# A change to a kernel

A Trainium2 kernel in raw Bass. Each change is traced through the code before it is run; then its result is given, and at the end why.

## The inputs

The reference program's inputs, by name, type and shape:

~~~text
x: float32 [50000, 160]
src: int32 [50000]
dst: int32 [50000]
edge_attr_10: float32 [50000, 10]
edge_attr_4: float32 [50000, 4]
edge_attr_8: float32 [50000, 8]
node_vec1: float32 [50000, 1]
L0_gnn_W1_s: float32 [64, 64]
L0_gnn_W1_v: float32 [32, 32]
L0_gnn_fc_w1: float32 [8, 64]
L0_gnn_fc_b1: float32 [64]
L0_gnn_fc_w2: float32 [64, 192]
L0_gnn_fc_b2: float32 [192]
L0_gnn_W2_s: float32 [96, 96]
L0_gnn_W2_v: float32 [96, 32]
L0_gnn_Wsc_s: float32 [64, 96]
L0_gnn_Wsc_v: float32 [32, 32]
L1_gnn_W_si0: float32 [64, 64]
L1_gnn_W_si1: float32 [32, 32]
L1_gnn_W_l1_0: float32 [64, 64]
L1_gnn_W_l1_1: float32 [32, 32]
L1_gnn_W_l2_00: float32 [64, 64]
L1_gnn_W_l2_10: float32 [32, 64]
L1_gnn_W_l2_01: float32 [64, 32]
L1_gnn_W_l2_11: float32 [32, 32]
L1_gnn_W_fc1: float32 [10, 100]
L1_gnn_W_fc2: float32 [100, 192]
~~~

## The kernel

This version passes the check below. Parts that the changes do not touch are left out, as marked.

~~~python
from contextlib import ExitStack
import numpy as np
import concourse.bass as bass
from concourse import mybir
F32 = mybir.dt.float32
I32 = mybir.dt.int32
BF16 = mybir.dt.bfloat16
ALU = mybir.AluOpType
ACT = mybir.ActivationFunctionType
AX = mybir.AxisListType
N = 50000
E = 50000
P = 128
MUL0, MUL1 = 64, 32
VEC = 3 * MUL1
D = MUL0 + VEC
SW = MUL0 + MUL1
# ... lines 18 to 20 left out
NT = 100
TILES = N // NT
PAIR = 2
NB = TILES // PAIR
RING = 8
ROW = 392
EP = P * ROW
CHUNKS = EP // P
REC = 6
LISTED = 512
TC = LISTED // P
EPS = 1e-5
PARTS = 3
HALF = P // PAIR
# ... lines 35 to 37 left out
HN = PARTS_X * NT
AHEAD, BEHIND = 3, 9
# ... lines 40 to 45 stand in the diff
    def __init__(self, n, m, uses, slot, half, tiles, serial):
        self.n, self.m, self.uses, self.slot, self.half, self.tiles, self.serial = n, m, uses, slot, half, tiles, serial
    def freed(self, depth):
        return self.n if self.serial else self.n - depth + 1
# ... lines 50 to 55 left out
def run_steps(step, count, begin=0):
# ... lines 57 to 65 left out
def hold(eng, sem, count):
    if isinstance(count, int) and count <= 0:
        return
    eng.wait_ge(sem, count)
def wait_apart(eng, sem, count, passed):
    if isinstance(count, int) and count <= 0:
        return
# ... lines 73 to 83 stand in the diff
            return ctx.enter_context(nc.sbuf_tensor(name, shape, dt))
        def ps(name, shape, dt=F32):
            return ctx.enter_context(nc.psum_tensor(name, shape, dt))
        def sem(name):
            return ctx.enter_context(nc.semaphore(name))
        ident = sb("ident", [P, P])
        iota_n = sb("iota_n", [P, PAIR, NT])
        neghalf = sb("neghalf", [P, 2 * PAIR])
# ... lines 92 to 97 stand in the diff
        win = sb("win", [P, S1, PAIR, REC], I32)
        starts = sb("starts", [TC, P], I32)
        tile_i = sb("tile_i", [P, TC], I32)
        bound = sb("bound", [P, 2 * TC])
        full = sb("full", [P, 2 * TC])
        low = sb("low", [P, 2 * TC])
        steps = sb("steps", [P, CHUNKS])
        ones = sb("ones", [P, P])
# ... lines 106 to 116 stand in the diff
        st = sb("st", [P, 2, 2, PAIR, 6])
        mv = sb("mv", [P, 2, 2, PAIR, 2])
# ... lines 119 to 128 left out
        ev = sb("ev", [P, S1, PAIR, 2, D])
# ... lines 130 to 135 left out
        pw = sb("pw", [P, PAIR, MUL0])
        qv = sb("qv", [P, PAIR, 3, MUL1])
        tv = sb("tv", [P, 2, PAIR, MUL1])
        msg = sb("msg", [P, 2, PAIR, 4, SW])
# ... lines 140 to 145 left out
        a_sb = sb("a_sb", [NT, TILES])
        long_a = sb("long_a", [NT, 1])
        hT_ps = ps("hT_ps", [P, PAIR, 512])
        xw_ps = ps("xw_ps", [P, PAIR, 512])
        agg_ps = ps("agg_ps", [P, PAIR, 512])
# ... lines 151 to 158 stand in the diff
    ident, iota_n, neghalf, zeros = v["ident"], v["iota_n"], v["neghalf"], v["zeros"]
    xn, xg, ee_sb, b2_parts, one_rows = v["xn"], v["xg"], v["ee_sb"], v["b2_parts"], v["one_rows"]
    dst_rows, dst_next, row_last = v["dst_rows"], v["dst_next"], v["row_last"]
    ee, ee_parts, fc1_parts = v["ee"], v["ee_parts"], v["fc1_parts"]
    long_tab, starts, agg_ps = v["long_tab"], v["starts"], v["agg_ps"]
    nf = ee[0].shape[0]
    e_buf = v["ev"][:, :, :, :, :].rearrange("p s j k c -> p (s j k c)")[:, 0:nf * ROW].rearrange("p (f r) -> p f r", r=ROW)
    e_parts = (v["hT"][:, :, :].rearrange("p s c -> p (s c)")[:, 0:PARTS * nf * ROW // 2].bitcast(BF16)
               .rearrange("p (g r) -> p g r", r=ROW))
    tile_i, bound, full, low, steps, ones, upper = (v[k] for k in ("tile_i", "bound", "full", "low", "steps", "ones", "upper"))
    iv = sb("iv", [P, 4 * P], I32)
    step_i = sb("step_i", [P, CHUNKS], I32)
    last_i = sb("last_i", [P, P], I32)
# ... lines 172 to 178 stand in the diff
    dflt = sb("dflt", [LISTED // 32, 32, 4], I32)
    w_parts = sb("w_parts", [nf + 1, PARTS, wts["fc1_0"].shape[1]], BF16)
# ... lines 181 to 191 stand in the diff
    s_w = sem("s_w")
    s_vec = v["s_vec"]
# ... lines 194 to 200 left out
    with nc.Block() as block:
        @block.sync
        def _(sp):
            sp.dma_start(last_i[:, :], row_last.partition_broadcast(P)).then_inc(s_last, 16)
            sp.dma_start(e_buf[:, :, :], ee[0].rearrange("f (p r) -> p f r", p=P)).then_inc(s_ee, 16)
            sp.dma_start(d_i[:, 0, :], dst_rows).then_inc(s_order, 16)
            sp.dma_start(d_i[:, 1, :], dst_next).then_inc(s_order, 16)
            for name in w:
                sp.dma_start(w[name][:, :], wts[name]).then_inc(s_w, 16)
            sp.dma_start(v["a_sb"][:, :], v["node_a"]).then_inc(s_w, 16)
            sp.wait_ge(s_iota, 5)
# ... lines 212 to 226 stand in the diff
                    hold(act, s_rest, 2 * (g - 1) + k + 1)
                    act.copy(e_parts[:, g * nf + k * nf // 2:g * nf + (k + 1) * nf // 2, :], e_buf[:, eh[k], :]).then_inc(s_cast, 1)
            act.wait_ge(s_wparts, 1)
            for g in range(PARTS):
                for i in range(PARTS):
                    at = (g * PARTS + i) * nf
                    act.dma_start(fc1_parts[at:at + nf, :], w_parts[0:nf, g, :]).then_inc(s_stack, 16)
                at = PARTS * PARTS * nf + g
                act.dma_start(fc1_parts[at:at + 1, :], w_parts[nf:nf + 1, g, :]).then_inc(s_stack, 16)
                for j in range(PAIR):
                    act.dma_start(b2_parts[j * HALF + g:j * HALF + g + 1, :], b_parts[:, g, :]).then_inc(s_stack, 16)
        @block.gpsimd
        def _(pool):
            pool.iota(tile_i[:, :], pattern=[[P, TC]], base=0, channel_multiplier=1).then_inc(s_iota, 1)
            pool.memset(one_rows[:, :], 1.0).then_inc(s_ones, 1)
# ... lines 242 to 257 left out
        def _(dve):
            def link(ins):
                count[0] += 1
                ins.then_inc(s_vec, 1)
                dve.wait_ge(s_vec, count[0])
# ... lines 263 to 300 left out
            ins.then_inc(s_wparts, 1)
# ... lines 302 to 304 left out
            for name, scale in (*((f"out{k}_0", agg0) for k in range(BLOCKS)), *((f"out{k}_1", agg1) for k in range(BLOCKS)),
                                ("fc1_1", 1 / np.sqrt(10.0))):
                dve.tensor_scalar(w[name][:, :], w[name][:, :], float(scale), None, ALU.mult)
            for name, scale in (("fc2_0", 1.0), ("fc2_1", np.sqrt(2.0) / np.sqrt(100.0))):
                ins = dve.tensor_scalar(w[name][:, :], w[name][:, :], float(scale), None, ALU.mult)
# ... lines 310 to 315 stand in the diff
                link(dve.tensor_scalar(scr[:, k % 2, :], found_i[:, k, :], bound[:, k:k + 1], 0.0, ALU.is_lt, ALU.add,
                                       accum_out=part[:, k:k + 1]))
            link(dve.scalar_tensor_tensor(out=low[:, :], in0=full[:, :], scalar=float(ROW), in1=part[:, :],
# ... lines 319 to 321 left out
            dve.tensor_scalar(low[:, :], low[:, :], ok[:, 0:1], None, ALU.mult).then_inc(s_to_pe, 1)
# ... lines 323 to 325 left out
        def _(pe):
            pe.wait_ge(s_to_pe, 1)
# ... lines 328 to 333 stand in the diff
        self.tile_i, self.bound, self.low, self.steps, self.ones, self.upper, self.ok = (
            v[k] for k in ("tile_i", "bound", "low", "steps", "ones", "upper", "ok"))
        self.scr = sb("scr_long", [P, CHUNKS])
        self.num = sb("num", [P, TC])
        self.chunks = sb("chunks", [P, TC])
        self.flag = sb("flag", [P, TC])
        self.pos = sb("pos", [P, TC])
        self.run = sb("run", [P, TC + 1])
        self.rec = sb("rec", [P, TC, 4])
        self.rec_i = sb("rec_i", [P, TC, 4], I32)
        self.pos_i = sb("pos_i", [P, TC], I32)
        self.tot_i = sb("tot_i", [P, 1], I32)
        self.s_list = v["s_list"]
        self.s_vec, self.links, self.s_to_pe, self.s_from_pe = v["s_vec"], v["links"], v["s_to_pe"], v["s_from_pe"]
        self.s_rec = sem("s_rec")
        self.s_scat = sem("s_scat")
        self.s_table = sem("s_table")
        self.table = v["ev"][P - 1:P].rearrange("p s j k c -> p (s j k c)")[:, 0:4 * LISTED + 1].bitcast(I32)
    def vector(self, dve):
        count = self.links
        def link(ins):
            count[0] += 1
            ins.then_inc(self.s_vec, 1)
            dve.wait_ge(self.s_vec, count[0])
        low, num, chunks, flag, pos, run, rec, bound, ok = self.low, self.num, self.chunks, self.flag, self.pos, self.run, self.rec, self.bound, self.ok
        link(dve.tensor_tensor(num[:, :], low[:, TC:2 * TC], low[:, 0:TC], ALU.subtract))
        for k in range(TC):
            link(dve.tensor_scalar(self.scr[:, :], self.steps[:, :], num[:, k:k + 1], 0.0, ALU.is_lt, ALU.add,
                                   accum_out=chunks[:, k:k + 1]))
        link(dve.tensor_scalar(chunks[:, :], chunks[:, :], -float(CHUNKS), ok[:, 0:1], ALU.add, ALU.mult))
        link(dve.tensor_scalar(chunks[:, :], chunks[:, :], float(CHUNKS), None, ALU.add))
        link(dve.tensor_scalar(flag[:, :], chunks[:, :], 1.5, None, ALU.is_gt))
        link(dve.tensor_scalar(pos[:, :], bound[:, 0:TC], float(N) - 0.5, None, ALU.is_lt))
        dve.tensor_tensor(flag[:, :], flag[:, :], pos[:, :], ALU.mult).then_inc(self.s_to_pe, 1)
        dve.wait_ge(self.s_from_pe, 3)
        link(dve.memset(run[:, 0:1], 0.0))
        for k in range(TC):
            link(dve.tensor_tensor(run[:, k + 1:k + 2], run[:, k:k + 1], self.agg_ps[:, 1, P + k:P + k + 1], ALU.add))
        link(dve.tensor_tensor(pos[:, :], run[:, 0:TC], self.agg_ps[:, 1, 0:TC], ALU.add))
        link(dve.tensor_scalar(pos[:, :], pos[:, :], -2.0 * LISTED, None, ALU.add))
        link(dve.tensor_tensor(pos[:, :], pos[:, :], flag[:, :], ALU.mult))
        link(dve.tensor_scalar(pos[:, :], pos[:, :], 2.0 * LISTED, None, ALU.add))
        dve.tensor_copy(self.pos_i[:, :], pos[:, :])
        link(dve.tensor_scalar(run[:, TC:TC + 1], run[:, TC:TC + 1], 1.0, None, ALU.max))
        dve.tensor_copy(self.tot_i[:, :], run[:, TC:TC + 1])
        dve.tensor_copy(rec[:, :, 0], self.tile_i[:, :])
        dve.tensor_copy(rec[:, :, 1], low[:, 0:TC])
        dve.tensor_copy(rec[:, :, 2], chunks[:, :])
        link(dve.tensor_copy(rec[:, :, 3], bound[:, 0:TC]))
        dve.tensor_copy(self.rec_i[:, :, :], rec[:, :, :]).then_inc(self.s_rec, 1)
# ... lines 384 to 387 left out
    def sync(self, sp):
        sp.wait_ge(self.s_rec, 1)
        sp.dma_start(self.long_num, self.tot_i[0:1, :]).then_inc(self.s_list, 16)
# ... lines 391 to 396 left out
    def copy_list(self, sp):
        sp.wait_ge(self.s_list, 32)
        sp.wait_ge(self.s_scat, 16 * TC)
        sp.dma_start(self.table[:, 0:4 * LISTED], self.long_tab.rearrange("a b -> (a b)").unsqueeze(0)).then_inc(self.s_table, 16)
        sp.dma_start(self.table[:, 4 * LISTED:4 * LISTED + 1], self.long_num).then_inc(self.s_table, 16)
    def count(self, eng):
        eng.wait_ge(self.s_table, 32)
# ... lines 404 to 406 left out
def one_layer(nc, ctx, layer, node_rows, edge_rows, new_dram, v):
    first = layer == 0
    w = {k[:-1]: t for k, t in v["w"].items() if k.endswith(str(layer))}
    ident, iota_n, neghalf, zeros = v["ident"], v["iota_n"], v["neghalf"], v["zeros"]
    win, starts, ee_sb, xg, xn, xo = v["win"], v["starts"], v["ee_sb"], v["xg"], v["xn"], v["xo"]
    st, mv, ve, rs, nmr, he, hn, she = v["st"], v["mv"], v["ve"], v["rs"], v["nmr"], v["he"], v["hn"], v["she"]
    hT, hid, xw_sb, pw, qv, tv, msg = v["hT"], v["hid"], v["xw_sb"], v["pw"], v["qv"], v["tv"], v["msg"]
# ... lines 414 to 420 stand in the diff
    if first:
        hid_ps = out_ps[:, 0, 2 * SW:2 * SW + P]
        w_ps = xw_ps[:, :, 0:xw]
    else:
        hid_ps = xw_ps[:, 1, 0:PAIR * P].rearrange("p (j e) -> p j e", j=PAIR)
        w_ps = xw_ps[:, 0, 0:PAIR * WN].rearrange("p (j c) -> p j c", j=PAIR)
# ... lines 427 to 437 stand in the diff
    long_tiles = v["long_tiles"]
    outw = SW if first else MUL0
    def sem(name):
        return ctx.enter_context(nc.semaphore(f"{name}{layer}"))
    def sem_first(name):
        return sem(name) if first else None
    win_in = v["win_sems"][layer]
    xn_in = [sem(f"xn_in{k}_") for k in range(S1)]
    xg_in = [sem(f"xg_in{k}_") for k in range(S1)]
    stored = [sem(f"stored{k}_") for k in range(S1)]
# ... lines 448 to 473 left out
    pw_ready = sem("pw_ready")
# ... lines 475 to 480 stand in the diff
    sel_ready = sem("sel_ready")
    agg_done = sem("agg_done")
# ... lines 483 to 487 left out
    rows_ready = sem("rows_ready")
# ... lines 489 to 494 left out
    def harmonics(t):
        return she[:, t.slot, 0:t.tiles, :] if first else win[:, t.slot, 0:t.tiles, 2:REC].bitcast(F32)
    def rows_of(dram, t):
        return dram[bass.ds(t.n * (PAIR * NT), PAIR * NT), :].rearrange("(j p) c -> p j c", p=NT)
    def in_parts(row):
        return row.rearrange("p (c m) -> p c m", c=PARTS_X)
    def wait_hT(eng, done, t, behind):
        eng.wait_ge(done, t.n + 1 if t.serial else min(t.n + behind + 1, NB))
    def second_pass(eng, n_long, load, chunk, finish):
        q = eng.alloc_register(f"chunks_before{layer}")
        eng.reg_mov(q, 0)
        with eng.Fori(0, n_long) as f:
            n_chunks = long_tiles.field(eng, f, 2, 1, CHUNKS)
            record = load(f)
# ... lines 509 to 512 left out
            done = eng.snap(q, min_val=1, max_val=TILES * CHUNKS)
            finish(Turn(done + (NB - 1), f + NB, done - 1, RING, 0, 1, True), record, f)
    def store_rows(eng, t):
# ... lines 516 to 531 stand in the diff
                if first:
                    hold(sp, she_ready, t.freed(RING))
# ... lines 534 to 539 stand in the diff
                if (u := T(LIST_AT)) and first and u.n == 0:
                    long_tiles.sync(sp)
                if (u := T(LIST_AT)) and first and u.n == LIST_AT:
                    long_tiles.copy_list(sp)
                if t:
# ... lines 545 to 550 left out
                        load_tile(t, j, first_edge[j])
                    if first:
# ... lines 553 to 562 stand in the diff
            n_long = run_steps(step, lambda: long_tiles.count(sp), -AHEAD if first else 0)
            edge = sp.alloc_register(f"edge{layer}")
            def load(f):
                tile = long_tiles.field(sp, f, 0, 0, TILES - 1)
                start = long_tiles.field(sp, f, 1, 0, EP - P)
                sp.reg_mov(edge, start)
# ... lines 569 to 576 stand in the diff
                sp.wait_ge(agg_done, t.n)
                load_waits(t)
                load_tile(t, 0, sp.snap(edge, min_val=0, max_val=EP - P))
                sp.reg_add(edge, edge, P)
                if first:
                    sp.dma_start(xn[0:NT, t.slot, 0, 0:D], node_rows[bass.ds(tile * NT, NT), :]).then_inc(xn_in[t.slot], 16)
            def finish(t, record, f):
                for k in range(RING):
                    sp.wait_ge(stored[k], per_store * len(range(k, NB, RING)))
                sp.wait_ge(ev_ready if first else rows_ready, t.m * PAIR + PAIR if first else t.m + 1)
# ... lines 587 to 604 stand in the diff
            def gather(t):
                wait_apart(pool, win_in[t.slot], (t.uses + 1) * (32 * t.tiles), passed)
                wait_apart(pool, he_ready if first else msg_ready, t.freed(RING), passed)
# ... lines 608 to 628 left out
            def step(T):
# ... lines 630 to 647 left out
        def _(dve):
# ... lines 649 to 664 left out
            def edge_h(t):
# ... lines 666 to 670 left out
                dve.tensor_tensor(he[:, t.half, :, 0:b, :], xg[:, t.slot, 0:b, :].rearrange(parts, c=PARTS_X), mean,
                                  ALU.subtract).then_inc(he_ready, 1)
            def residual(t):
# ... lines 674 to 677 left out
                parts = "p j (c m) -> p j c m"
                dve.tensor_tensor(xo[0:NT, t.slot, 0:b, :].rearrange(parts, c=PARTS_X), xn[0:NT, t.slot, 0:b, :].rearrange(parts, c=PARTS_X),
# ... lines 680 to 686 stand in the diff
                                  ALU.add).then_inc(base_added, 1)
            def scales(t):
# ... lines 689 to 691 left out
                dve.scalar_tensor_tensor(out=nmr[:, t.half, 0:b], in0=mv[:, t.half, 1, 0:b, 0], scalar=-1.0,
                                         in1=rs[:, t.half, 1, 0:b], op0=ALU.mult, op1=ALU.mult).then_inc(nmr_ready, 1)
                r = rs[:, t.half, 0, 0:b]
                hold(dve, scaled_ready, t.freed(RING))
                dve.tensor_tensor(she[:, t.slot, 0:b, :], win[:, t.slot, 0:b, 2:REC].bitcast(F32), r.unsqueeze(2).to_broadcast([P, b, 4]),
                                  ALU.mult).then_inc(she_ready, 1)
            def one_hot(t):
                b = t.tiles
                dve.wait_ge(win_in[t.slot], (t.uses + 1) * (32 * b))
                hold(dve, agg_done, t.freed(2))
                if t.serial:
                    dve.wait_ge(base_set, t.m - (NB - 1))
                    dve.tensor_copy(dst_f[:, :], win[:, t.slot, 0, 1:2]).then_inc(dst_ready, 1)
                    dve.wait_ge(dst_ready, t.uses + 1)
                    ins = dve.tensor_scalar(sel[:, t.half, 0, :], iota_n[:, 0, :], dst_f[:, 0:1], base[:, 0:1], ALU.subtract, ALU.is_equal)
                else:
                    rows = win[:, t.slot, 0:b, 1:2].to_broadcast([P, b, NT])
                    ins = dve.scalar_tensor_tensor(out=sel[:, t.half, 0:b, :], in0=iota_n[:, 0:b, :], scalar=float(t.n * PAIR * NT), in1=rows,
                                                   op0=ALU.add, op1=ALU.is_equal)
                ins.then_inc(sel_ready, 1)
            def operands(t):
# ... lines 713 to 717 left out
                e1 = harmonics(t)[:, :, 1:4].unsqueeze(3)
                return b, x_s, x_v, wt, e1
            def products(t):
                b, x_s, x_v, wt, e1 = operands(t)
                dve.wait_ge(xw_copied, t.n + 1)
                if first:
                    dve.wait_ge(she_ready, t.n + 1)
# ... lines 725 to 736 stand in the diff
                b, x_s, x_v, wt, e1 = operands(t)
                dve.wait_ge(scaled_ready, t.n + 1)
# ... lines 739 to 744 left out
                dve.tensor_tensor(msg[:, t.half, 0:b, 0, MUL0:SW], tv[:, 1, 0:b, :], wt[:, :, W_VV:W_SS],
                                  ALU.mult).then_inc(msg_ready, 1)
            def gated_vectors(t):
# ... lines 748 to 751 left out
                dve.tensor_tensor(g[:, :, SW:2 * SW].rearrange("p j (c m) -> p j c m", c=3),
                                  o[:, :, SW:2 * SW].rearrange("p j (c m) -> p j c m", c=3),
                                  g[:, :, 0:MUL1].unsqueeze(2).to_broadcast([NT, b, 3, MUL1]), ALU.mult).then_inc(gated_ready, 1)
            def new_rows(t):
                b = t.tiles
                if first:
# ... lines 758 to 760 left out
                    dve.tensor_tensor(xo[0:NT, t.slot, 0:b, 0:D], xo[0:NT, t.slot, 0:b, 0:D], g[:, :, MUL1:2 * SW],
                                      ALU.add).then_inc(rows_ready, 1)
                else:
                    dve.wait_ge(out_done, t.m + 1)
                    dve.wait_ge(base_added, t.m + 1)
                    for j in range(b):
                        ins = dve.scalar_tensor_tensor(out=xo[0:NT, t.slot, j, 0:D], in0=rows_ps[t.half][0:NT, j, :],
# ... lines 768 to 788 left out
            def step(T):
# ... lines 790 to 811 left out
                    one_hot(t)
                if (t := T(0)) and first:
# ... lines 814 to 819 stand in the diff
            def load(f):
                dve.wait_ge(base_in, f * 32 + 32)
                dve.tensor_scalar(base[:, 0:1], base_i[:, :], -1.0, None, ALU.mult).then_inc(base_set, 1)
# ... lines 823 to 846 left out
        def _(act):
# ... lines 848 to 855 left out
            def node_h(t):
# ... lines 857 to 859 left out
                for j in range(t.tiles):
                    ins = act.activation(hn[0:NT, t.half, :, j, :], in_parts(xn[0:NT, t.slot, j, :]), ACT.Relu, bias=nmr[0:NT, t.half, j:j + 1],
                                         scale=rs[0:NT, t.half, 1, j:j + 1])
                ins.then_inc(hn_ready, 1)
            def copy_hT(t):
# ... lines 865 to 869 left out
                act.copy(hT[:, t.slot, HE + NT:HE + HN], far_ps).then_inc(hT_copied, 1)
            def copy_xw(t):
# ... lines 872 to 874 left out
                if first:
                    act.copy(xw_sb[:, t.half, 0:b, 0:D + W_SS], xw_ps[:, 0:b, 0:D + W_SS]).then_inc(xw_copied, 1)
                    act.wait_ge(she_ready, t.n + 1)
                else:
                    act.copy(xw_sb[:, t.half, 0:b, D:D + W_SS], w_ps[:, 0:b, 0:W_SS]).then_inc(xw_copied, 1)
                    act.wait_ge(win_in[t.slot], (t.uses + 1) * (32 * b))
                for j in range(b):
# ... lines 882 to 887 stand in the diff
                    act.wait_ge(agg_closed, t.m - (NB - 1))
                else:
                    act.wait_ge(agg_done, t.n + 1)
# ... lines 891 to 893 left out
            def gates(t):
                if not first:
                    return
                b = t.tiles
                act.wait_ge(out_done, t.m + 1)
# ... lines 899 to 907 stand in the diff
                for j in range(t.tiles):
                    ins = act.activation(h2[:, :, j, :], in_parts(xo[0:NT, t.slot, j, :]), ACT.Relu, bias=nmr2[:, t.half, j:j + 1],
                                         scale=rs2[:, t.half, j:j + 1])
                ins.then_inc(h2_ready, 1)
            def copy_hT2(t):
# ... lines 913 to 916 left out
                act.copy(hT2[:, :], hT2_ps).then_inc(hT2_copied, 1)
            def scale_pre(t):
                act.wait_ge(pre_done, t.m + 1)
                for j in reversed(range(t.tiles)):
# ... lines 921 to 932 stand in the diff
                    node_h(t)
# ... lines 934 to 938 left out
                    copy_xw(t)
                if t := T(1):
# ... lines 941 to 948 stand in the diff
                if first:
# ... lines 950 to 955 stand in the diff
                if first:
# ... lines 957 to 962 left out
        def _(pe):
# ... lines 964 to 980 left out
            def radial(t):
                pe.wait_ge(win_in[t.slot], (t.uses + 1) * (32 * t.tiles))
                hold(pe, hid_ready, t.freed(1))
                if first:
# ... lines 985 to 993 stand in the diff
                    pe.wait_ge(hT_copied, t.n + 1)
# ... lines 995 to 1011 left out
                ins.then_inc(xw_done, 1)
# ... lines 1013 to 1018 stand in the diff
                for j in range(t.tiles):
# ... lines 1020 to 1022 left out
                ins.then_inc(agg_done, 1)
            def outputs(t):
                pe.wait_ge(aggT_copied, t.m + 1)
                hold(pe, rows_ready, t.freed_m(deep))
                if first:
                    pe.wait_ge(hid_ready, t.n + 1 if t.serial else min(t.n + BESIDE, NB))
                rows = rows_ps[0 if first else t.half]
# ... lines 1030 to 1061 left out
            def step(T):
# ... lines 1063 to 1096 left out
def kernel(**inputs):
# ... lines 1098 to 1101 left out
    def rows(v):
        return v.reshape(-1, MUL1, 3).transpose(0, 2, 1).reshape(-1, VEC)
# ... lines 1104 to 1109 left out
    edge_rec = np.zeros((EP, REC), np.int32)
# ... lines 1111 to 1120 left out
    for layer, name in enumerate(("edge_attr_8", "edge_attr_10")):
# ... lines 1122 to 1127 left out
        return np.concatenate([t, t], axis=0)
    def out_blocks(layer, scalars, vectors):
# ... lines 1130 to 1132 left out
        for c in range(3):
            t[(c + 1) * SW:(c + 2) * SW, outw + c * MUL1:outw + (c + 1) * MUL1] = vectors
        return {f"out{k}_{layer}": t[k * P:(k + 1) * P, c0:c1] for k, (c0, c1) in enumerate(out_cols(outw))}
# ... lines 1136 to 1145 stand in the diff
        return np.concatenate([m[:, MUL0:SW], m[:, :MUL0]], axis=1)
    g0 = {k[7:]: v for k, v in a.items() if k.startswith("L0_gnn_")}
    g1 = {k[7:]: v for k, v in a.items() if k.startswith("L1_gnn_")}
    weights = {
        "fc1_0": beside(np.concatenate([g0["fc_w1"], g0["fc_b1"][None]], axis=0)),
        "fc2_0": by_use(np.concatenate([g0["fc_w2"], g0["fc_w2"]], axis=0)), "b2_0": by_use(g0["fc_b2"][None]),
# ... lines 1152 to 1158 stand in the diff
    }
    arrays.update(weights)
# ... lines 1161 to 1172 left out
~~~

## The check

Each version is built for the chip and then run in the instruction-level simulator with its race detector on. The run must end, and the outputs must be finite and agree with the reference within bounds. A version can fail by a data race, a semaphore race, a deadlock, NaN or inf, wrong values, a read of memory that it has not written, or a refusal by the build. The simulator fills memory that was never written with NaN and refuses most reads of bytes that still belong to an earlier tile.

## Change 1, to the kernel above

~~~diff
--- before.py
+++ after.py
@@ -40,6 +40,8 @@
 PRE = 8
 BESIDE = 4
 LIST_AT = 40
+FEATS = 2
+STAGES = 4
 COUNT_AT = 3 * LIST_AT
 LAST = 6
 class Turn:
@@ -73,11 +75,11 @@
     eng.wait_ge(sem, count)
     eng.sem_inc(passed, 1)
 def build(nc, x, node_a, node_col, edge_rec, dst_rows, dst_next, row_last, ee, wts, out):
-    xmid = nc.dram_tensor("xmid", [N, D], F32, kind="Internal").ap()
-    sources = nc.dram_tensor("sources", [2, N, D], F32, kind="Internal").ap()
+    middle = nc.dram_tensor("middle", [N, 2, D], F32, kind="Internal").ap()
+    sources = nc.dram_tensor("sources", [N, D], F32, kind="Internal").ap()
     long_tab = nc.dram_tensor("long_tab", [LISTED, 4], I32, kind="Internal").ap()
     nf = ee[0].shape[0]
-    ee_parts = nc.dram_tensor("ee_parts", [PARTS * nf, EP], BF16, kind="Internal").ap()
+    ee_parts = [nc.dram_tensor(f"ee_parts{k}", [PARTS * e.shape[0], EP], BF16, kind="Internal").ap() for k, e in enumerate(ee)]
     long_num = nc.dram_tensor("long_num", [1, 1], I32, kind="Internal").ap()
     with ExitStack() as ctx:
         def sb(name, shape, dt=F32):
@@ -92,6 +94,9 @@
         zeros = sb("zeros", [P, 4 * P])
         w = {name: sb("w_" + name, list(ap.shape)) for name, ap in wts.items()}
         fc1_parts = sb("fc1_parts", [PARTS * PARTS * nf + PARTS, wts["fc1_0"].shape[1]], BF16)
+        nf1 = ee[1].shape[0]
+        fc1_parts1 = sb("fc1_parts1", [PARTS * PARTS * nf1, wts["fc1_1"].shape[1]], BF16)
+        w_parts1 = sb("w_parts1", [nf1, PARTS, wts["fc1_1"].shape[1]], BF16)
         one_rows = sb("one_rows", [P, P], BF16)
         b2_parts = sb("b2_parts", [P, WN], BF16)
         S1 = RING + 1
@@ -106,11 +111,13 @@
         upper = sb("upper", [P, P])
         ok = sb("ok", [P, 1])
         s_list = sem("s_list")
+        s_ee, s_cast, s_rest, s_parts, s_wparts = (sem(n) for n in ("s_ee", "s_cast", "s_rest", "s_parts", "s_wparts"))
+        found_i = sb("found_i", [P, 2 * TC, ROW], I32)
         s_vec = sem("s_vec")
         s_to_pe = sem("s_to_pe")
         s_from_pe = sem("s_from_pe")
         links = [0]
-        ee_sb = sb("ee_sb", [SW, S1, PAIR, 2 * P], BF16)
+        ee_sb = sb("ee_sb", [SW, S1, PAIR, P], BF16)
         xg = sb("xg", [P, S1, PAIR, XW])
         xn = sb("xn", [P, S1, PAIR, XW])
         xo = sb("xo", [P, S1, PAIR, XW])
@@ -151,8 +158,9 @@
         out_ps = ps("out_ps", [P, PAIR, 512])
         setup(nc, ctx, sb, sem, dict(locals()))
         long_tiles = LongTiles(nc, sb, sem, dict(locals()))
+        second_features = SecondFeatures(nc, sb, sem, dict(locals()))
         win_sems = [[sem(f"win_in{k}_{layer}") for k in range(S1)] for layer in range(2)]
-        for layer, (node_rows, edge_rows, new_dram) in enumerate([(x, x, xmid), (xmid, sources[0], out)]):
+        for layer, (node_rows, edge_rows, new_dram) in enumerate([(x, x, middle[:, 0, :]), (middle, sources, out)]):
             one_layer(nc, ctx, layer, node_rows, edge_rows, new_dram, dict(locals()))
 def setup(nc, ctx, sb, sem, v):
     w, wts = v["w"], v["wts"]
@@ -172,7 +180,7 @@
     d_i = sb("d_i", [P, 2, ROW], I32)
     scr = sb("scr", [P, 2, ROW])
     full_i = sb("full_i", [P, 2 * TC], I32)
-    found_i = sb("found_i", [P, 2 * TC, ROW], I32)
+    found_i = v["found_i"]
     part = sb("part", [P, 2 * TC])
     bad = sb("bad", [P, 1])
     ok = v["ok"]
@@ -181,11 +189,11 @@
     b_parts = sb("b_parts", [1, PARTS, WN], BF16)
     s_last = sem("s_last")
     s_order = sem("s_order")
-    s_ee = sem("s_ee")
-    s_cast = sem("s_cast")
-    s_rest = sem("s_rest")
-    s_parts = sem("s_parts")
-    s_wparts = sem("s_wparts")
+    s_ee = v["s_ee"]
+    s_cast = v["s_cast"]
+    s_rest = v["s_rest"]
+    s_parts = v["s_parts"]
+    s_wparts = v["s_wparts"]
     s_stack = sem("s_stack")
     s_iota = sem("s_iota")
     s_ones = sem("s_ones")
@@ -212,15 +220,15 @@
             sp.dma_start(long_tab.rearrange("(a b) c -> a b c", b=32), dflt[:, :, :]).then_inc(s_list, 16)
             for g in range(PARTS):
                 sp.wait_ge(s_cast, 2 * (g + 1))
-                sp.dma_start(ee_parts[g * nf:(g + 1) * nf, :].rearrange("f (p r) -> p f r", p=P), e_parts[:, g * nf:(g + 1) * nf, :]).then_inc(s_parts, 16)
+                sp.dma_start(ee_parts[0][g * nf:(g + 1) * nf, :].rearrange("f (p r) -> p f r", p=P), e_parts[:, g * nf:(g + 1) * nf, :]).then_inc(s_parts, 16)
             sp.wait_ge(s_list, 16)
             sp.wait_ge(s_parts, 16 * PARTS)
             sp.wait_ge(s_stack, 16 * (PARTS * PARTS + PARTS + PARTS * PAIR))
         @block.scalar
         def _(act):
             act.wait_ge(s_ones, 1)
-            act.copy(ee_sb[:, :, :, :].rearrange("p s j (h e) -> p (s j h) e", h=2),
-                     one_rows[0:SW, :].unsqueeze(1).to_broadcast([SW, 2 * PAIR * (RING + 1), P]))
+            act.copy(ee_sb[:, :, :, :].rearrange("p s j e -> p (s j) e"),
+                     one_rows[0:SW, :].unsqueeze(1).to_broadcast([SW, PAIR * (RING + 1), P]))
             act.wait_ge(s_ee, 16)
             for g in range(PARTS):
                 for k in range(2):
@@ -310,6 +318,12 @@
             link(ins)
             for name in ("fc2_0", "fc2_1"):
                 dve.tensor_scalar(w[name][:, W_VV:W_SS], w[name][:, W_VV:W_SS], float(r3), None, ALU.mult)
+            for g in range(PARTS):
+                ins = dve.tensor_copy(v["w_parts1"][:, g, :], w["fc1_1"][:, :])
+                if g < PARTS - 1:
+                    link(ins)
+                    link(dve.tensor_tensor(w["fc1_1"][:, :], w["fc1_1"][:, :], v["w_parts1"][:, g, :], ALU.subtract))
+            ins.then_inc(s_wparts, 1)
             remainder(1)
             for k in range(2 * TC):
                 dve.wait_ge(s_found[k // TC], 16 * TC)
@@ -328,6 +342,61 @@
             pe.matmul(agg_ps[:, 0, 0:1], ones[:, :], bad[:, :], start=True, stop=True).then_inc(s_from_pe, 1)
             pe.wait_ge(s_to_pe, 2)
             pe.transpose(agg_ps[0:TC, 1, 0:P], low[:, 0:TC], ident[:, :]).then_inc(s_from_pe, 1)
+class SecondFeatures:
+    def __init__(self, nc, sb, sem, v):
+        self.ee, self.parts_out, self.fc1, self.w_parts = v["ee"][1], v["ee_parts"][1], v["fc1_parts1"], v["w_parts1"]
+        self.nf = self.ee.shape[0]
+        self.e = v["found_i"][:, :, :].bitcast(F32).rearrange("p (b f) r -> p b f r", f=FEATS)
+        self.part = sb("part1", [P, STAGES, PARTS, FEATS, ROW], BF16)
+        self.s_ee, self.s_cast, self.s_rest, self.s_parts, self.s_wparts = (v[k] for k in ("s_ee", "s_cast", "s_rest", "s_parts", "s_wparts"))
+        self.cast0, self.rest0, self.parts0 = 2 * PARTS, 2 * (PARTS - 1), 16 * PARTS
+        self.n = self.nf // FEATS
+    def rows(self, c):
+        return slice(c * FEATS, (c + 1) * FEATS)
+    def casts(self, c, g):
+        return self.cast0 + sum(min(max(c + g - q, 0), self.n) for q in range(PARTS)) + sum(1 for q in range(g + 1) if 0 <= c + g - q < self.n)
+    def rests(self, c, g):
+        return self.rest0 + sum(min(max(c + g - q, 0), self.n) for q in range(PARTS - 1)) + sum(1 for q in range(g + 1) if 0 <= c + g - q < self.n)
+    def sync(self, sp, step):
+        if 0 <= step < self.n:
+            c = step
+            sp.wait_ge(self.s_ee, 16 * (c + 1))
+            if c >= STAGES:
+                sp.wait_ge(self.s_cast, self.casts(c - STAGES, PARTS - 1))
+            sp.dma_start(self.e[:, c % STAGES, :, :], self.ee[self.rows(c), :].rearrange("f (p r) -> p f r", p=P)).then_inc(self.s_ee, 16)
+        if 0 <= step - STAGES < self.n:
+            c = step - STAGES
+            sp.wait_ge(self.s_cast, self.casts(c, PARTS - 1))
+            sp.wait_ge(self.s_parts, self.parts0 + 16 * PARTS * c)
+            for g in range(PARTS):
+                to = self.parts_out[g * self.nf + c * FEATS:g * self.nf + (c + 1) * FEATS, :].rearrange("f (p r) -> p f r", p=P)
+                sp.dma_start(to, self.part[:, c % STAGES, g, :, :]).then_inc(self.s_parts, 16)
+        if step == STAGES + self.n:
+            sp.wait_ge(self.s_wparts, 2)
+            for g in range(PARTS):
+                for i in range(PARTS):
+                    at = (g * PARTS + i) * self.nf
+                    sp.dma_start(self.fc1[at:at + self.nf, :], self.w_parts[:, g, :]).then_inc(self.s_parts, 16)
+    def scalar(self, act, step):
+        for g in range(PARTS):
+            c = step - 1 - g
+            if 0 <= c < self.n:
+                if g == 0:
+                    act.wait_ge(self.s_ee, 16 * (c + 2))
+                    if c >= STAGES:
+                        act.wait_ge(self.s_parts, self.parts0 + 16 * PARTS * (c - STAGES + 1))
+                else:
+                    act.wait_ge(self.s_rest, self.rests(c, g - 1))
+                act.copy(self.part[:, c % STAGES, g, :, :], self.e[:, c % STAGES, :, :]).then_inc(self.s_cast, 1)
+    def vector(self, dve, step):
+        for g in range(PARTS - 1):
+            c = step - 1 - g
+            if 0 <= c < self.n:
+                dve.wait_ge(self.s_cast, self.casts(c, g))
+                e = self.e[:, c % STAGES, :, :]
+                dve.tensor_tensor(e, e, self.part[:, c % STAGES, g, :, :], ALU.subtract).then_inc(self.s_rest, 1)
+    def stored(self, sp):
+        sp.wait_ge(self.s_parts, self.parts0 + 16 * PARTS * (self.n + PARTS))
 class LongTiles:
     def __init__(self, nc, sb, sem, v):
         self.agg_ps, self.long_tab, self.long_num = v["agg_ps"], v["long_tab"], v["long_num"]
@@ -414,7 +483,7 @@
     base, base_i, sel, aggT, fe = v["base"], v["base_i"], v["sel"], v["aggT"], v["fe"]
     st2, mv2, ve2, rs2, nmr2, h2, hT2, ev = (v[k] for k in ("st2", "mv2", "ve2", "rs2", "nmr2", "h2", "hT2", "ev"))
     hT_ps, xw_ps, agg_ps, out_ps = v["hT_ps"], v["xw_ps"], v["agg_ps"], v["out_ps"]
-    sources, a_sb, long_a, node_col = v["sources"], v["a_sb"], v["long_a"], v["node_col"]
+    made, a_sb, long_a, node_col = (v["sources"], v["middle"][:, 1, :]), v["a_sb"], v["long_a"], v["node_col"]
     xw = D + WN
     pre_ps = hT_ps[:, :, 0:2 * D].rearrange("p j (k c) -> p j k c", k=2)
     near_ps, far_ps, hT2_ps = hT_ps[:, 0, 0:HE + NT], hT_ps[:, 1, 0:2 * NT], hT_ps[:, 1, 2 * NT:2 * NT + HN]
@@ -427,11 +496,11 @@
     sums_ps = [agg_ps, agg_ps if first else hT_ps]
     rows_ps = [out_ps] if first else [out_ps[:, h, 0:PAIR * D].rearrange("p (j c) -> p j c", j=PAIR) for h in range(2)]
     deep = 1 if first else 2
-    edge_rec, long_tab, long_num, ee = v["edge_rec"], v["long_tab"], v["long_num"], v["ee_parts"] if layer == 0 else v["ee"][1]
+    edge_rec, long_tab, long_num, ee = v["edge_rec"], v["long_tab"], v["long_num"], v["ee_parts"][layer]
     nrow = ee.shape[0]
-    krad = PARTS * nrow + PARTS if first else SW
-    ee_all = ee_sb[:, :, :, 0:P] if first else ee_sb[:, :, :, :].bitcast(F32)
-    fc1 = v["fc1_parts"] if first else w["fc1_"]
+    krad = PARTS * nrow + PARTS if first else PARTS * nrow
+    fc1 = v["fc1_parts" if first else "fc1_parts1"]
+    second_features = v["second_features"]
     hidden = 64 if first else 100
     one_rows, b2_parts = v["one_rows"], v["b2_parts"]
     S1 = RING + 1
@@ -475,6 +544,7 @@
     qv_ready = sem("qv_ready")
     tv_ready = sem("tv_ready")
     msg_ready = sem("msg_ready")
+    spread_ready = None if first else sem("spread_ready")
     base_set = sem("base_set")
     dst_ready = sem("dst_ready")
     dst_f = v["dst_f"]
@@ -516,16 +586,14 @@
         eng.wait_ge(ev_ready, t.m * PAIR + PAIR)
         eng.dma_start(rows_of(new_dram, t), xo[0:NT, t.slot, :, 0:D]).then_inc(stored[t.slot], 16)
         for k in range(2):
-            eng.dma_start(rows_of(sources[k], t), ev[0:NT, t.slot, :, k, :]).then_inc(stored[t.slot], 16)
+            eng.dma_start(rows_of(made[k], t), ev[0:NT, t.slot, :, k, :]).then_inc(stored[t.slot], 16)
     with nc.Block() as block:
         @block.sync
         def _(sp):
             def load_tile(t, j, start):
                 sp.dma_start(win[:, t.slot, j, :], edge_rec[bass.ds(start, P), :]).then_inc(win_in[t.slot], 16)
-                rows = ee[:, bass.ds(start, P)]
-                if first:
-                    rows = rows.unsqueeze(0).to_broadcast([PARTS, nrow, P])
-                sp.dma_start(ee_all[0:PARTS * nrow if first else nrow, t.slot, j, :], rows).then_inc(win_in[t.slot], 16)
+                rows = ee[:, bass.ds(start, P)].unsqueeze(0).to_broadcast([PARTS, nrow, P])
+                sp.dma_start(ee_sb[0:PARTS * nrow, t.slot, j, :], rows).then_inc(win_in[t.slot], 16)
             cols = new_dram.shape[1]
             def load_waits(t):
                 hold(sp, sel_ready, t.freed(RING))
@@ -534,6 +602,7 @@
                     hold(sp, xo_ready, t.freed(RING))
                 else:
                     hold(sp, msg_ready, t.freed(RING))
+                    hold(sp, spread_ready, t.freed(RING))
                 hold(sp, hid_done, t.freed(RING))
             def step(T):
                 t = T(-AHEAD)
@@ -553,10 +622,15 @@
                         sp.dma_start(xn[0:NT, t.slot, :, 0:D], rows_of(node_rows, t)).then_inc(xn_in[t.slot], 16)
                 if (t := T(0)) and not first:
                     hold(sp, base_added, t.freed_m(RING))
-                    sp.dma_start(ev[0:NT, t.slot, :, 0, :], rows_of(node_rows, t)).then_inc(xn_in[t.slot], 16)
-                    sp.dma_start(ev[0:NT, t.slot, :, 1, :], rows_of(sources[1], t)).then_inc(xn_in[t.slot], 16)
+                    both = node_rows[bass.ds(t.n * (PAIR * NT), PAIR * NT), :, :].rearrange("(j p) k c -> p j k c", p=NT)
+                    sp.dma_start(ev[0:NT, t.slot, :, :, :], both).then_inc(xn_in[t.slot], 16)
                 if (t := T(PRE + 1)) and first and t.n < NB - LAST:
                     store_rows(sp, t)
+                if (t := T(7)) and not first:
+                    sp.wait_ge(rows_ready, t.m + 1)
+                    sp.dma_start(rows_of(new_dram, t), xo[0:NT, t.slot, :, 0:D]).then_inc(stored[t.slot], 16)
+                if first and T(0):
+                    second_features.sync(sp, T(0).n)
             regs = [sp.alloc_register(f"first_edge{layer}_{k}") for k in range(RING * PAIR)]
             if not first:
                 sp.load(regs, starts[0:1, 0:RING * PAIR])
@@ -569,8 +643,7 @@
                 sp.dma_start(base_i[:, :], long_tab[bass.ds(f, 1), 3:4].partition_broadcast(P)).then_inc(base_in, 16)
                 sp.dma_start(long_a[:, :], node_col[bass.ds(tile * NT, NT), :]).then_inc(base_in, 16)
                 if not first:
-                    sp.dma_start(ev[0:NT, RING, 0, 0, :], node_rows[bass.ds(tile * NT, NT), :]).then_inc(xn_in[RING], 16)
-                    sp.dma_start(ev[0:NT, RING, 0, 1, :], sources[1, bass.ds(tile * NT, NT), :]).then_inc(xn_in[RING], 16)
+                    sp.dma_start(ev[0:NT, RING, 0, :, :], node_rows[bass.ds(tile * NT, NT), :, :]).then_inc(xn_in[RING], 16)
                 return tile, start
             def chunk(t, record, j):
                 tile, start = record
@@ -587,18 +660,21 @@
                 sp.dma_start(new_dram[bass.ds(record[0] * NT, NT), :], xo[0:NT, t.slot, 0, 0:cols]).then_inc(stored[RING], 16)
                 if first:
                     for k in range(2):
-                        sp.dma_start(sources[k, bass.ds(record[0] * NT, NT), :], ev[0:NT, t.slot, 0, k, :]).then_inc(stored[RING], 16)
+                        sp.dma_start(made[k][bass.ds(record[0] * NT, NT), :], ev[0:NT, t.slot, 0, k, :]).then_inc(stored[RING], 16)
                 wait_apart(sp, stored[RING], f * per_store + per_store, passed)
             if first:
                 sp.load(regs, starts[0:1, 0:RING * PAIR])
                 sp.wait_ge(sel_ready, NB)
                 sp.wait_ge(she_ready, NB)
                 sp.wait_ge(hid_done, NB)
+                second_features.stored(sp)
+                second = v["ee_parts"][1]
                 for n in range(AHEAD):
                     for j in range(PAIR):
                         begin = sp.snap(regs[n * PAIR + j], min_val=0, max_val=EP - P)
                         sp.dma_start(win[:, n, j, :], edge_rec[bass.ds(begin, P), :]).then_inc(v["win_sems"][1][n], 16)
-                        sp.dma_start(ee_sb[:, :, :, :].bitcast(F32)[0:v["ee"][1].shape[0], n, j, :], v["ee"][1][:, bass.ds(begin, P)]).then_inc(v["win_sems"][1][n], 16)
+                        nrow1 = second.shape[0]
+                        sp.dma_start(ee_sb[0:PARTS * nrow1, n, j, :], second[:, bass.ds(begin, P)].unsqueeze(0).to_broadcast([PARTS, nrow1, P])).then_inc(v["win_sems"][1][n], 16)
             second_pass(sp, n_long, load, chunk, finish)
         @block.gpsimd
         def _(pool):
@@ -680,7 +756,7 @@
                                   hn[0:NT, t.half, :, 0:b, :].rearrange("p c j m -> p j c m"), ALU.add).then_inc(xo_ready, 1)
             def add_base(t):
                 b = t.tiles
-                dve.wait_ge(xn_in[t.slot], (t.m - (NB - 1)) * 32 if t.serial else (t.uses + 1) * 32)
+                dve.wait_ge(xn_in[t.slot], (t.m - (NB - 1)) * 16 if t.serial else (t.uses + 1) * 16)
                 if not t.serial:
                     hold(dve, stored[t.slot], t.uses * per_store)
                 dve.tensor_tensor(xo[0:NT, t.slot, 0:b, 0:D], ev[0:NT, t.slot, 0:b, 0, :], ev[0:NT, t.slot, 0:b, 1, :],
@@ -725,12 +801,15 @@
                 else:
                     dve.wait_ge(xg_in[t.slot], (t.uses + 1) * (16 * b))
                     dve.wait_ge(win_in[t.slot], (t.uses + 1) * (32 * b))
+                if not first:
+                    hold(dve, spread_ready, t.freed(1))
                 dve.tensor_tensor(pw[:, 0:b, :], x_s, wt[:, :, W_SV:W_VV], ALU.mult).then_inc(pw_ready, 1)
                 dve.tensor_tensor(qv[:, 0:b, :, :], x_v, e1.to_broadcast([P, b, 3, MUL1]), ALU.mult).then_inc(qv_ready, 1)
                 hold(dve, agg_done, t.freed(2))
-                dve.wait_ge(pw_ready, t.n + 1)
-                dve.tensor_tensor(msg[:, t.half, 0:b, 1:4, 0:MUL0], pw[:, 0:b, :].unsqueeze(2).to_broadcast([P, b, 3, MUL0]),
-                                  e1.to_broadcast([P, b, 3, MUL0]), ALU.mult)
+                if first:
+                    dve.wait_ge(pw_ready, t.n + 1)
+                    dve.tensor_tensor(msg[:, t.half, 0:b, 1:4, 0:MUL0], pw[:, 0:b, :].unsqueeze(2).to_broadcast([P, b, 3, MUL0]),
+                                      e1.to_broadcast([P, b, 3, MUL0]), ALU.mult)
                 dve.wait_ge(qv_ready, t.n + 1)
                 dve.tensor_tensor(tv[:, 0, 0:b, :], qv[:, 0:b, 0, :], qv[:, 0:b, 1, :], ALU.add).then_inc(tv_ready, 1)
             def messages(t):
@@ -814,6 +893,8 @@
                     edge_h(t)
                 if (t := T(5)) and not first:
                     add_base(t)
+                if (t := T(0)) and first:
+                    second_features.vector(dve, t.n)
             if first:
                 long_tiles.vector(dve)
             n_long = run_steps(step, lambda: long_tiles.count(dve))
@@ -882,6 +963,13 @@
                     ins = act.activation(xw_sb[:, t.half, j, D + W_SS:D + WN], w_ps[:, j, xw - SW:xw] if first else w_ps[:, j, W_SS:WN],
                                          ACT.Copy, scale=harmonics(t)[:, j, 0:1])
                 ins.then_inc(scaled_ready, 1)
+            def spread(t, j):
+                act.wait_ge(pw_ready, t.n + 1)
+                hold(act, agg_done, t.freed(2))
+                for c in range(3):
+                    ins = act.activation(msg[:, t.half, j, 1 + c, 0:MUL0], pw[:, j, :], ACT.Copy, scale=harmonics(t)[:, j, 1 + c:2 + c])
+                if j == t.tiles - 1:
+                    ins.then_inc(spread_ready, 1)
             def copy_agg(t):
                 b = t.tiles
                 if t.serial:
@@ -899,9 +987,6 @@
                 hold(act, rows_ready, t.freed_m(2))
                 act.activation(fe[0:NT, t.half, 0:b, 0:SW], out_ps[0:NT, 0:b, 0:SW],
                                ACT.Silu).then_inc(gates_ready, 1)
-            def store(t):
-                act.wait_ge(rows_ready, t.m + 1)
-                act.dma_start(rows_of(new_dram, t), xo[0:NT, t.slot, :, 0:D]).then_inc(stored[t.slot], 16)
             def node_h2(t):
                 act.wait_ge(nmr2_ready, t.m + 1)
                 hold(act, hT2_done, t.freed_m(1))
@@ -921,12 +1006,18 @@
                     act.activation(ev[0:NT, t.slot, j, :, :], pre_ps[0:NT, j, :, :], ACT.Copy,
                                    scale=node_attr(t, j)).then_inc(ev_ready, PAIR // t.tiles)
             def step(T):
+                if (t := T(0)) and first:
+                    second_features.scalar(act, t.n)
                 if (t := T(PRE)) and first:
                     copy_hT2(t)
                 if (t := T(2)) and first:
                     copy_hT(t)
+                if (t := T(3)) and not first:
+                    spread(t, 0)
                 if t := T(4):
                     copy_agg(t)
+                if (t := T(3)) and not first:
+                    spread(t, 1)
                 if (t := T(7)) and first:
                     node_h2(t)
                 if (t := T(1)) and first:
@@ -941,8 +1032,6 @@
                     hidden_act(t)
                 if (t := T(PRE)) and first and t.n >= NB - LAST:
                     store_rows(act, t)
-                if (t := T(6)) and not first:
-                    store(t)
             n_long = run_steps(step, lambda: long_tiles.count(act))
             def chunk(t, record, j):
                 hidden_act(t)
@@ -950,6 +1039,8 @@
                     node_h(t)
                     copy_hT(t)
                 copy_xw(t)
+                if not first:
+                    spread(t, 0)
             def finish(t, record, f):
                 copy_agg(t)
                 gates(t)
@@ -985,9 +1076,9 @@
                     hold(pe, gated_ready, t.m if t.serial else t.n - BESIDE + 1)
                 for j in range(t.tiles):
                     if first:
-                        ins = pe.matmul(hid_ps, fc1[:, j * HALF:j * HALF + P], ee_all[0:krad, t.slot, j, :], start=j == 0, stop=j == t.tiles - 1)
+                        ins = pe.matmul(hid_ps, fc1[:, j * HALF:j * HALF + P], ee_sb[0:krad, t.slot, j, :], start=j == 0, stop=j == t.tiles - 1)
                     else:
-                        ins = pe.matmul(hid_ps[0:fc1.shape[1], j, :], fc1[:, :], ee_all[0:krad, t.slot, j, :], start=True, stop=True)
+                        ins = pe.matmul(hid_ps[0:fc1.shape[1], j, :], fc1[:, :], ee_sb[0:krad, t.slot, j, :], start=True, stop=True)
                 ins.then_inc(hid_done, 1)
             def edges(t):
                 if first:
@@ -1013,6 +1104,8 @@
             def sums(t):
                 flat = msg[:, :, :, :, :].rearrange("p h j c m -> p h j (c m)")
                 pe.wait_ge(msg_ready, t.n + 1)
+                if not first:
+                    pe.wait_ge(spread_ready, t.n + 1)
                 pe.wait_ge(sel_ready, t.n + 1)
                 if not t.serial:
                     hold(pe, aggT_copied, t.freed_m(deep))
@@ -1136,10 +1229,6 @@
     def by_use(m):
         ss, sv, vs, vv = np.split(m, np.cumsum([MUL0, MUL0, MUL1]), axis=1)
         return np.concatenate([sv, vv, ss, vs], axis=1)
-    def below(m):
-        t = np.zeros((SW, m.shape[1]), np.float32)
-        t[:m.shape[0]] = m
-        return t
     def beside(m):
         return np.concatenate([m, np.zeros_like(m), m], axis=1)
     def gates_first(m):
@@ -1152,7 +1241,7 @@
         "lin0": halves([g0["W1_s"]], [g0["W1_v"]]),
         "sc0": halves([gates_first(g0["Wsc_s"])], [g0["Wsc_v"]]),
         **out_blocks(0, gates_first(g0["W2_s"]), g0["W2_v"]),
-        "fc1_1": below(g1["W_fc1"]), "fc2_1": by_use(g1["W_fc2"]),
+        "fc1_1": g1["W_fc1"], "fc2_1": by_use(g1["W_fc2"]),
         "pre": halves([g1["W_l1_0"], g1["W_si0"]], [g1["W_l1_1"], g1["W_si1"]]),
         **out_blocks(1, np.concatenate([g1["W_l2_00"], g1["W_l2_10"]], axis=0),
                      np.concatenate([g1["W_l2_01"], g1["W_l2_11"]], axis=0)),
~~~

### Trace

1. Hunks in order.
- Constants FEATS=2 and STAGES=4.
- DRAM: `xmid` and the second `sources` plane become `middle [N,2,D]`, `sources` becomes `[N,D]`, and `ee_parts` becomes a list of two.
- SBUF: `fc1_parts1`, `w_parts1` and `part1` are added, `found_i` and five semaphores move to `build`, and `ee_sb` loses half of its last axis.
- Setup: `ee_parts[0]`, the ones fill, and a split of `fc1_1` with a second `s_wparts` increment.
- `SecondFeatures` is new, called from SP, ACT and DVE at T(0) of layer 0.
- Layer 1: radial operands turn bf16, base loads become one DMA, and `add_base` counts 16.
- Layer 1: `spread` on ACT replaces a DVE product, with `spread_ready`.
- Layer 1: the output store moves from ACT T(6) to SP T(7).
- Host: `below` goes.

2. Shapes of the radial product. The names and `1 / np.sqrt(10.0)` point to nf1=10. `ee_parts[1]` has 30 rows, and the broadcast `[PARTS, nrow, P]` gives 90 rows, within SW=96. `krad = PARTS * nrow` is 90 and `fc1_parts1` has 9*10=90 rows. Row k*30+i*10+f holds feature part i, and weight row (g*3+i)*10+f holds weight part g, so all nine products are summed. Both operands are bf16 and the output is fp32 in `hid_ps[0:100, j, :]`. Layer 0 keeps 72 loaded rows plus three rows of ones, 75.

3. Do the ones survive? The fill covers 2*9=18 blocks of 128 columns, the whole tile. The prefetch for layer 1 overwrites rows 0 to 89 of slots 0 to 2, after `sp.wait_ge(hid_done, NB)`. The serial pass of layer 0 uses slot 8, which keeps its ones at rows 72 to 74.

4. Weight split. `link(ins)` before the `fc2` scaling waits on a later DVE instruction than the scaling of `fc1_1`. Copy g=0 is linked, the subtract is linked, the same for g=1, and copy g=2 raises `s_wparts` to 2. ACT's wait for 1 is met by the first increment, on the same in-order engine, and the new wait for 2 needs both. Neither wait is ambiguous.

5. Cast counts. ACT's order is step 1: (0,0); step 2: (1,0),(0,1); step 3: (2,0),(1,1),(0,2). `casts(0,2)` is 6 + (2+1+0) + 3 = 12, and the sixth new cast is (0,2), so it is exact. For c=4, g=2 the formula gives 6 + (5+5+4) + 1 = 21, the last of 15 casts: exact. `rests(0,0)` = 4+0+1 = 5. `rests(0,1)` = 4+(1+0)+2 = 7, and DVE's order (0,0),(1,0),(0,1) agrees. The base of 4 fits the setup's waits, whose largest is 2*(2-1)+1+1=4; the setup increments themselves are left out.

6. Can DMAs sharing a semaphore meet a wait early? The Trainium skill's DMA page says that partial completions of a later DMA can fill an earlier count. Load c is issued only after `s_ee` reaches 16*(c+1), all earlier loads, so one is in flight. Stores of chunk c are issued after 48+48c, so three are in flight, and every wait asks for a full group. The nine weight DMAs follow the last group, and `stored` asks 48+48*(5+3)=432, everything issued. No wait rests on a partial group.

7. Buffer reuse. The only second use is c=4, in slot 0. SP waits for `casts(0,2)` before reloading `e`; that cast waited for `rests(0,1)`, so DVE's reads and writes are over. ACT writes part slot 0 after `s_parts` reaches 96, the chunk 0 stores. Between rests, the write by (c,0) reaches (c,1) through the cast (c,1), which waits for `rests(c,0)`. `found_i` holds 8*392 words, exactly STAGES*FEATS*392, and its gathers and readers belong to the setup block.

8. Does `SecondFeatures` close a cycle? At SP step s the wait is for cast (s-4,2), made at the start of ACT step s-1. That cast needs the rest at the end of DVE step s-2. Tiles up to s+2 were loaded by earlier SP steps, since loads run three ahead. ACT step s waits for the end of DVE step s-1, and DVE step s waits for a cast at the head of ACT step s. A cycle would need DVE step s-1 to wait for something ACT makes in step s. The full DVE and ACT schedules are left out; nothing printed shows such a wait. NB=250 steps cover step 9, where the weight DMAs go out.

9. First read of the new DRAM. Layer 0's SP calls `second_features.stored(sp)` before the prefetch reads `ee_parts[1]`. `fc1_parts1` is complete at the same wait, and PE reads it only in the next block.

10. Base rows. Layer 0 writes `middle[:,0]` as rows and `made[1] = middle[:,1]` from ev k=1; `sources` takes k=0, which layer 1 gathers. The load `(j p) k c -> p j k c` fills `ev[0:NT, slot, :, :, :]` with k=0 rows and k=1 base, the two operands that `add_base` adds. One DMA per tile gives 16, matching `(t.uses + 1) * 16`; the serial tile issues one too, matching `(t.m - (NB - 1)) * 16`. The three store DMAs per tile remain, so `per_store` need not change.

11. `spread` data ordering. DVE writes single-buffered `pw` for tile n after `spread_ready` reaches n, so tile n-1 has been read. ACT waits for `pw_ready` n+1. It writes `msg` half n%2 after `agg_done` reaches n-1, closing tile n-2. PE waits for both `msg_ready` and `spread_ready` n+1. The increment follows j=1 on in-order ACT, which covers j=0. ACT's channels 1 to 3, columns 0 to 63 are the region DVE no longer writes in layer 1. `win` is released by the added hold on `spread_ready`; its arrival was waited for in ACT's `copy_xw`. The scale is a `[P,1]` fp32 operand, which ScalarE accepts.

12. `spread` as a deadlock. In ACT step s it treats tile s-3 and needs `products(s-3)`, which needs `copy_xw(s-3)`. The T offset of `copy_xw` is left out. Since it follows both halves of `spread` in the step, it must be below 3 for this to run. `copy_hT` is at T(2) and `hidden_act` comes after `copy_xw`, which fits T(2), though it is not printed. With T(2), `products(s-2)` waits for `spread(s-3)`, which precedes `copy_xw(s-2)` on ACT. `copy_agg(s-4)` between the halves needs `spread(s-4)` from the previous step. In the serial chunk `spread` follows `copy_xw`; t.n=NB asks for NB earlier spreads, all made.

13. Store move. SP at step s waits for rows of tile s-7, while `add_base` is at T(5) and the old store stood at T(6). That wait needs no load of a tile beyond those already issued. The reuse of `xo` still waits on `stored[t.slot]`, and tile s-13 stored at step s-6 satisfies `add_base(s-5)`. The serial `finish` waits for all stored slots, and `tot` is at least 1, so the pass runs.

14. Space. `part1` adds 4*3*2*392*2=18816 bytes, weights 800, and `ee_sb` gives back 4608: about 15 KB net per partition. Not all allocations are printed, so no total can be formed. One semaphore per run is truly new.

15. Weighing. No fault is established. The riskiest new access is ACT's read of single-buffered `pw` and its write of `msg`; it is closed by `hold(dve, spread_ready, t.freed(1))` and `pe.wait_ge(spread_ready, t.n + 1)`. The residual risk is a wait cycle through unprinted step offsets, then space. The forecast is a pass.

Verdict before the run: it passes the check (chance of passing: 84 in 100).

### Result

The version passed the check. It also gave the right result on a Trainium2 chip.

## Why change 1 passed

A near version failed with a semaphore race:

~~~text
SemaphoreRace: Activation (I-29104) waits for semaphore $104 s_parts >= 96, which can be met by SP (I-483) (incremented it to 64), SP (I-484) (incremented it to 80), SP (I-485) (incremented it to 96) and also by SP (I-513) (incremented it to 112), SP (I-514) (incremented it to 128), SP (I-515) (incremented it to 144): on hardware the wait may pass after either.
~~~

From that version to this one:

~~~diff
--- before.py
+++ after.py
@@ -368,4 +368,5 @@
             c = step - STAGES
             sp.wait_ge(self.s_cast, self.casts(c, PARTS - 1))
+            sp.wait_ge(self.s_parts, self.parts0 + 16 * PARTS * c)
             for g in range(PARTS):
                 to = self.parts_out[g * self.nf + c * FEATS:g * self.nf + (c + 1) * FEATS, :].rearrange("f (p r) -> p f r", p=P)
~~~

The riskiest place is the count on `s_parts` that frees a slot of `part`. Chunk c's three stores raise it by 48 from a base of 48, so chunk 0 ends at 96 and chunk 1 at 144. For c=4, ACT waits for `self.parts0 + 16 * PARTS * (c - STAGES + 1)` = 96 before it overwrites slot 0.

The near version lacks `sp.wait_ge(self.s_parts, self.parts0 + 16 * PARTS * c)`. SP could then issue chunk 1's stores (I-513 to I-515 in the message) while chunk 0's (I-483 to I-485) were in flight. The message names exactly this: Activation I-29104 waits for 96, which either set of increments can meet.

The rule is in the message and in the Trainium skill's DMA page: engines finish independently, and a later DMA's early completions can fill an earlier count. On a chip without the line, ACT could overwrite a part still being read; no chip run of that version is shown.

With the line, chunk 1's stores go out only at 96 and chunk 4's only at 240. The passing version ran clean under the race detector and gave the right result on the chip.

The trace in hindsight. Step 6 decided it: it found that chunk c's stores follow 48+48c and that every wait asks for a full group, which is the line the near version lacks. Step 7 names what the wait for 96 protects.

The counts 12, 21, 5, 7 and 432 recount as given.

Steps 5, 8 and 12 rested on left-out setup increments and step offsets; step 2 took nf1=10 from names; step 14 had no full space total. The pass settles that no cycle arises in the tested run, that the build finds room, and that the counts fit.

To carry over. When several groups of DMAs raise one semaphore and another engine waits for an intermediate total to reuse a buffer, check that each group which the wait does not count is issued only after the full count of the groups it does count, or after the wait itself.
